# A change to a kernel

A Trainium2 kernel in raw Bass. Each change is traced through the code before it is run; then its result is given, and at the end why.

## The inputs

From the reference program:

~~~python
kernel_name = 'mk_audio_tower_d2_tok_audfeat512_r4_c8bde2'
~~~

The reference program's inputs, by name, type and shape:

~~~text
x: float32 [16, 750, 64]
L0_tok_W: float32 [128, 320]
L0_tok_b: float32 [128]
L0_tok_gamma: float32 [128]
L0_tok_beta: float32 [128]
L0_attn_Wg: float32 [384, 128]
L0_attn_bg: float32 [384]
L0_attn_Wlr: float32 [1, 128]
L0_attn_blr: float32 [1]
L0_attn_Wo: float32 [128, 128]
L0_attn_bo: float32 [128]
L0_ffn_gate_weight: float32 [128, 16]
L0_ffn_w1: float32 [16, 128, 128]
L0_ffn_b1: float32 [16, 128]
L0_ffn_w2: float32 [16, 128, 128]
L0_ffn_b2: float32 [16, 128]
L1_attn_video_embeds: float32 [64, 12, 128]
L1_attn_ln1_g: float32 [128]
L1_attn_ln1_b: float32 [128]
L1_attn_Wq: float32 [128, 128]
L1_attn_bq: float32 [128]
L1_attn_Wk: float32 [128, 128]
L1_attn_bk: float32 [128]
L1_attn_Wv: float32 [128, 128]
L1_attn_bv: float32 [128]
L1_attn_Wo: float32 [128, 128]
L1_attn_bo: float32 [128]
L1_attn_Wl: float32 [128, 128]
L1_attn_bl: float32 [128]
L1_attn_ln2_g: float32 [128]
L1_attn_ln2_b: float32 [128]
L1_attn_ln3_g: float32 [128]
L1_attn_ln3_b: float32 [128]
L1_ffn_gate_w: float32 [128, 8]
L1_ffn_gate_b: float32 [8]
L1_ffn_w1: float32 [8, 128, 256]
L1_ffn_b1: float32 [8, 256]
L1_ffn_w2: float32 [8, 256, 128]
L1_ffn_b2: float32 [8, 128]
~~~

## The kernel

This version passes the check below. Parts that the changes do not touch are left out, as marked.

~~~python
from contextlib import ExitStack
import numpy as np
import concourse.bass as bass
from concourse import mybir
ALU = mybir.AluOpType
ACT = mybir.ActivationFunctionType
F32 = mybir.dt.float32
BF16 = mybir.dt.bfloat16
AX_X = mybir.AxisListType.X
P = 128
B = 16
T_IN = 750
CTX = 5
T = T_IN - CTX + 1
C = 128
NC = 6
LAST = T - (NC - 1) * P
TP = NC * P
NCH = B * NC
PAIRS = B // 2
HALF_T = T // 2
EVEN = ((0, HALF_T + 1), (HALF_T + 1, HALF_T - 1))
GC = 3
GW = GC * P
# ... lines 25 to 29 left out
E1 = 8
NV = 64
FR = 12
NFREE = (384, T - 384)
EPS = 1e-5
def rows(c):
    return P if c < NC - 1 else LAST
class Ctx:
    pass
def phase_scope(nc, k):
# ... lines 40 to 42 left out
    def sb(name, shape, dt=F32):
        return stack.enter_context(nc.sbuf_tensor(name, shape, dt))
    def sem(name):
        taken.append(stack.enter_context(nc.semaphore(name)))
        return taken[-1]
# ... lines 48 to 52 left out
def conv_phase(nc, k):
    stack, sb, sem = phase_scope(nc, k)
    with stack:
# ... lines 56 to 58 left out
        RING = 3
        xh, xl = sb("c_xh", [P, RING, T_IN], F32R), sb("c_xl", [P, RING, T_IN], F32R)
# ... lines 61 to 68 left out
        conv_ps, conv_relu, stats = sem("conv_ps"), sem("conv_relu"), sem("conv_stats")
# ... lines 70 to 74 left out
        with nc.Block() as block:
# ... lines 76 to 124 left out
            def _(act):
# ... lines 126 to 139 left out
                for b in range(B):
                    if b + 2 < B:
                        high(b + 2)
                    for half in range(2):
                        act.wait_ge(conv_ps, 2 * b + half + 1)
                        at, wide = EVEN[half]
                        nc.scalar.activation(yT[:, b, at:at + wide], k.ps[:, b % 2 * 2 + half, 0:wide], ACT.Relu,
                                             bias=k.conv_b[:, 0:1]).then_inc(conv_relu, 1)
# ... lines 148 to 185 left out
        with nc.Block() as block:
# ... lines 187 to 190 left out
            def _(pool):
                for b in range(B):
                    pool.wait_ge(tr_ps, b + 1)
                    nc.gpsimd.tensor_scalar(yn[:, b % 2, 0:T], yT[:, b, :], bsc[:, 2:3], bsc[:, 3:4],
                                            ALU.mult, ALU.add).then_inc(yn_ready, 1)
            @block.vector
            def _(dve):
                def stats(b):
# ... lines 199 to 205 left out
                dve.wait_ge(counted, B)
            @block.tensor
            def _(pe):
                pe.sem_inc(tr_ps, 2)
# ... lines 210 to 219 left out
            def _(act):
                act.sem_inc(h_stored, 2)
                act.wait_ge(pads, 1)
                with act.Fori(0, PAIRS) as i:
                    for par in range(2):
# ... lines 225 to 229 left out
                        nc.scalar.activation(k.h[0:LAST, b, NC - 1, :],
                                             k.psf[0:LAST, o + 5 * P:o + 6 * P], ACT.Copy).then_inc(h_stored, 1)
def norm_phase(nc, k, tag, twice=False, shift=False):
    stack, sb, sem = phase_scope(nc, k)
    with stack:
# ... lines 235 to 239 left out
        with nc.Block() as block:
# ... lines 241 to 273 left out
            def _(act):
                act.wait_ge(chain, chain0 + 7)
                nc.scalar.activation(tmp[:, 2, :], tmp[:, 1, :], ACT.Sqrt, bias=k.eps[:, 0:1]).then_inc(rooted, 1)
                if twice:
                    act.wait_ge(chain, chain0 + 10)
                    nc.scalar.activation(tmp[:, 2, :], tmp[:, 3, :], ACT.Sqrt, bias=k.eps[:, 0:1]).then_inc(rooted, 1)
def over_pairs(eng, body):
# ... lines 281 to 286 stand in the diff
        self.xl = sb(tag + "xl", [P, 4, GC, P])
        self.xT = sb(tag + "xT", [P, 2, TP])
        self.normed, self.turned, self.moved = sem(tag + "normed"), sem(tag + "turned"), sem(tag + "moved")
    def norm(self, i, g, src):
        for j in range(GC):
            c = (g % 2) * GC + j
            at = i * (2 * NC) + ((g // 2) * NC + c)
# ... lines 294 to 313 left out
    def move(self, act, i, g, bank, scale=None, bias=None):
# ... lines 315 to 324 left out
def delta_phase(nc, k):
    stack, sb, sem = phase_scope(nc, k)
    with stack:
        BS = 16
        BIG = 2 * BS
# ... lines 330 to 332 left out
        xl = sb("d_xl", [P, 4, GC, P])
        yb = sb("yb", [P, 4, GC, P])
        xT = sb("d_xT", [P, 2, 2, TP])
# ... lines 336 to 379 left out
        def bc(row, n, w=P):
            return row[:, None, :].to_broadcast([P, n, w])
        def seq(t, par):
            return t[:, par * NC:(par + 1) * NC]
# ... lines 384 to 394 left out
        with nc.Block() as block:
            @block.vector
            def _(dve):
                def norm(i, g):
                    for j in range(GC):
                        c = (g % 2) * GC + j
                        at = i * (2 * NC) + ((g // 2) * NC + c)
# ... lines 402 to 469 left out
                def stats(i, par):
                    dve.wait_ge(h_ready, i * 4 + (2 * par + 2 + 4))
                    for c in range(NC):
                        at = i * (2 * NC) + (par * NC + c)
# ... lines 474 to 478 left out
                def body(i, p, before_last, last_pair):
                    q = 1 - p
                    more = not (before_last or last_pair)
                    for c in range(NC):
                        for par in range(2):
                            if c:
                                dve.wait_ge(r_ps, i * UP + ((c - 1) * 2 + par + 1))
                                nc.vector.tensor_tensor(R[:, par, :], kvl[:, p, par * NC + c, C:2 * C],
                                                        k.ps[:, par * 4, 0:P], ALU.subtract).then_inc(r_ready, 1)
                        for par in range(2):
                            dve.wait_ge(u_ps, i * 12 + (c * 2 + par + 1))
                            nc.vector.tensor_scalar(UU[:, par, P:2 * P], k.ps[:, par * 4, 0:P],
                                                    kvl[:, p, par * NC + c, 2 * C:2 * C + 1], None, ALU.mult)
                            nc.vector.tensor_copy(UU[:, par, 0:P], k.ps[:, par * 4, 0:P]).then_inc(u_ready, 1)
                        if c == 1 and not last_pair:
                            for par in range(2):
                                gram(i + 1, par)
                        if c in (3, 4) and more:
                            for g in (2 * c - 6, 2 * c - 5):
                                dve.wait_ge(turned, i * 4 + (g + 5))
                                norm(i + 2, g)
                    for par in range(2):
                        dve.wait_ge(m_ps, i * 2 + (par + 1))
                        nc.vector.tensor_tensor(bb[:, par, :], k.ps[:, par * 4, 0:P], k.bo0[:, :],
                                                ALU.add).then_inc(bb_ready, 1)
                    dve.wait_ge(bb_ready, i * 2 + 2)
                    for g in range(4):
                        par = g // 2
                        dve.wait_ge(y_ps, i * 4 + (g + 1))
                        dve.wait_ge(h_ready, i * 4 + (g + 1))
                        nc.vector.tensor_tensor(yb[:, g], k.ps[:, par * 4 + g % 2, 0:GW].rearrange("p (c t) -> p c t", t=P),
                                                bc(bb[:, par, :], GC), ALU.add).then_inc(yb_ready, 1)
                    if more:
                        part(i + 2, p, range(12))
                    if not last_pair:
                        levels(i + 1, False, p if more else None)
# ... lines 515 to 532 left out
            def _(pool):
# ... lines 534 to 545 left out
                def added(i):
# ... lines 547 to 559 left out
            def _(sp):
# ... lines 561 to 564 left out
                for i in range(PAIRS - 2):
# ... lines 566 to 568 left out
                    for b in range(P // BIG):
                        at = slice(b * BIG, (b + 1) * BIG)
# ... lines 571 to 584 left out
                    for b in range(P // BIG):
                        at = slice(b * BIG, (b + 1) * BIG)
                        sp.dma_start(D[at, :, at], k.blocks[1, b].rearrange("m j i -> j m i")).then_inc(db_out, 16)
            @block.scalar
            def _(act):
# ... lines 590 to 617 left out
                def body(i, p, before_last, last_pair):
                    q = 1 - p
                    for c in range(NC):
                        if c == 0 and not last_pair:
                            keys(i + 1, q)
                        for par in range(2):
                            act.wait_ge(sk_ps, i * 12 + (c * 2 + par + 1))
                            if c < NC - 1:
                                nc.scalar.activation(S[:, par, :], k.ps[:, par * 4 + 1, 0:P], ACT.Copy).then_inc(s_ready, 1)
                            else:
                                nc.scalar.activation(kvs[:, par, :], k.ps[:, par * 4 + 1, P:2 * P],
                                                     ACT.Copy).then_inc(kvs_ready, 1)
                        if c == 0 and not last_pair:
                            for par in range(2):
                                unit(par)
                    for par in range(2):
                        act.wait_ge(pt_ps, i * 2 + (par + 1))
                        nc.scalar.activation(PT[:, par, :], k.ps[:, par * 4, 0:P + 1], ACT.Copy).then_inc(pt_ready, 1)
                    for par in range(2):
                        act.wait_ge(m_ps, i * 2 + (par + 1))
                        nc.scalar.activation(M[:, par, :], k.ps[:, par * 4 + 1, 0:P], ACT.Copy).then_inc(m_ready, 1)
                    if not (before_last or last_pair):
                        keys_in(i + 2, p)
                    if not last_pair:
                        levels(i + 1)
# ... lines 643 to 654 left out
            def _(pe):
                def front(i, q, kind, x):
# ... lines 657 to 731 left out
                def body(i, p, before_last, last_pair):
# ... lines 733 to 790 left out
class ExpertOrder:
    TILES = 2 * E0 * CAP // P
    BATCHES = 6
    LEAD = 4
# ... lines 795 to 817 left out
    def parts(self, tile):
# ... lines 819 to 829 left out
    def front(self):
# ... lines 831 to 840 left out
    def units(self):
        out = []
        pieces, front = self.pieces(), self.front()
        N = len(pieces)
        ends = [lo + tile * P < E0 * CAP * (par + 1) == hi + tile * P for tile, par, lo, hi in pieces]
        parts = [2.5 if ends[(m + self.LEAD) % N] else 1 for m in range(N)]
        shares = [int(len(front) * sum(parts[:m]) / sum(parts)) for m in range(N)] + [len(front)]
        for at in range(self.LEAD - N, PAIRS * N):
# ... lines 849 to 872 left out
def expert_choice_phase(nc, k):
    stack, sb, sem = phase_scope(nc, k)
    with stack:
        F32R = mybir.dt.float32r
        HB = B // 2
        order = ExpertOrder()
        units = order.units()
        TILES = order.TILES
        HT = TILES * PAIRS // 2
# ... lines 882 to 905 left out
        gates = sb("gates", [P, 2 * HT])
# ... lines 907 to 912 left out
        lg_ps, lg_free, chain, expd = (sem(x) for x in ("lg_ps", "lg_free", "sm_chain", "sm_exp"))
# ... lines 914 to 918 left out
        t_ps, t_moved, hid_ps, hid_ready, o_ps, o_ready = (
# ... lines 920 to 933 left out
        with nc.Block() as block:
# ... lines 935 to 958 left out
            def _(dve):
                for i in range(HP):
                    for g in range(4):
# ... lines 962 to 964 left out
                        for j in range(GC):
                            at = chunk(i, g, j)
# ... lines 967 to 1013 left out
                for p, kind, x in units:
# ... lines 1015 to 1034 left out
                    elif kind == "added":
# ... lines 1036 to 1039 left out
                        if s == 0:
                            hh = k.h[:, b, 0:GC, :]
                            nc.vector.tensor_tensor(hh, hh, bank, ALU.add).then_inc(h_added, 1)
                        else:
                            hh = k.h[:, b, GC:NC - 1, :]
                            nc.vector.tensor_tensor(hh, hh, bank[:, 0:GC - 1, :], ALU.add)
                            hh = k.h[0:LAST, b, NC - 1, :]
# ... lines 1047 to 1080 left out
            def _(act):
                def normed(i, g):
                    act.wait_ge(nt.turned, (i - 1) * 4 + (g + 1))
                    act.wait_ge(kept[g], i * 16 * (1 + g % 2))
                    for j in range(GC):
                        at = chunk(i, g, j)
                        last = nc.scalar.activation(nt.xl[:, g, j, :], k.h[:, at // NC, at % NC, :], ACT.Identity,
                                                    bias=k.mean[:, at:at + 1], scale=k.rstd[:, at:at + 1])
                    last.then_inc(nt.normed, 1)
                def logits(i):
# ... lines 1091 to 1094 left out
                def exponent(hf):
                    act.wait_ge(chain, 5 * hf + 2)
                    part = z[:, hf * HCH:(hf + 1) * HCH, :]
                    nc.scalar.activation(part, part, ACT.Exp).then_inc(expd, 1)
# ... lines 1099 to 1272 left out
def video_phase(nc, k):
    stack, sb, sem = phase_scope(nc, k)
    with stack:
# ... lines 1276 to 1282 left out
        stats, rooted, chain, normed = sem("v_stats"), sem("v_root"), sem("v_chain"), sem("v_normed")
        vt_ps, vt_ready, k_ps, v_ps, laid, vd_ready = (
            sem(x) for x in ("vt_ps", "vt_ready", "vk_ps", "vv_ps", "v_laid", "vd_ready"))
        with nc.Block() as block:
# ... lines 1287 to 1318 left out
            def _(act):
# ... lines 1320 to 1322 left out
                nc.scalar.activation(vT[:, :], k.psf[:, 0:NC * P], ACT.Identity, scale=k.g1[:, 0:1],
                                     bias=k.b1n[:, 0:1]).then_inc(vt_ready, 1)
# ... lines 1325 to 1340 left out
def attention_phase(nc, k):
    stack, sb, sem = phase_scope(nc, k)
    with stack:
# ... lines 1344 to 1357 left out
        tree, summed, rd_ready, w_ready, a_ps, a_ready, o_ps, o_ready = (
            sem(x) for x in ("tree", "summed", "rd_ready", "aw_ready", "a_ps", "a_ready", "ao_ps", "ao_ready"))
        logged = sem("logged")
        ST = 2 * NC
# ... lines 1362 to 1379 left out
        with nc.Block() as block:
# ... lines 1381 to 1417 left out
            def _(act):
                def norm(i, g):
                    for j in range(GC):
                        c = (g % 2) * GC + j
                        at = i * ST + (g // 2) * NC + c
# ... lines 1423 to 1471 left out
            def _(pool):
                for n in range(NCH):
                    e, m = eb[:, n % 4], wide(n)
                    if n >= 2:
                        pool.wait_ge(summed, n - 1)
                    for s in range(3):
                        pool.wait_ge(e_ready, 3 * n + s + 1)
                        v = s * FB
                        nc.gpsimd.tensor_tensor(t1[:, n % 2, 0:m, 2 * s:2 * s + 2].rearrange("p t v -> p v t"),
                                                e[:, v:v + 2, 0:m], e[:, v + 2:v + 4, 0:m], ALU.add).then_inc(tree, 1)
            @block.tensor
            def _(pe):
# ... lines 1484 to 1492 left out
                for n in range(NCH + 5):
                    a = n - 4
                    logits, values = n < NCH, 0 <= a < NCH
# ... lines 1496 to 1536 left out
                    if 0 <= o < NCH:
# ... lines 1538 to 1540 left out
                        elif before:
                            pe.wait_ge(q_ready, before[0] * 4 + before[1] + 1)
                        elif o:
                            pe.wait_ge(o_ready, o)
                        nc.tensor.matmul(k.ps[:, 7, 0:P], ones[:, :], bo3[:, :], start=True, stop=False)
                        nc.tensor.matmul(k.ps[:, 7, 0:P], aT[:, o % 2, :], k.wo1[:, :],
                                         start=False, stop=True).then_inc(o_ps, 1)
# ... lines 1548 to 1554 stand in the diff
    def pair(self, last_pair):
        out = []
# ... lines 1557 to 1575 stand in the diff
    def bank(self, n):
        return (n + len(self.PROLOGUE)) % 4
    def vectors(self, pieces):
        return sum(kind in self.BY_VECTOR for kind, _, _ in pieces)
    def filled(self, i, n):
        return i * len(self.steady) + (len(self.PROLOGUE) + n + 1)
    def emptied(self, i, n, by_vector, last_pair=False):
        pieces = self.PROLOGUE + self.of(last_pair)[:n + 1]
        v, steady_v = self.vectors(pieces), self.vectors(self.steady)
        if by_vector:
            return i * steady_v + v
        return i * (len(self.steady) - steady_v) + (len(pieces) - v)
    def find(self, kind, x, par, last_pair=False):
        return next(n for n, (k, y, u) in enumerate(self.of(last_pair)) if (k, y) == (kind, x) and u // E1 == par)
def tail_phase(nc, k):
    stack, sb, sem = phase_scope(nc, k)
    with stack:
        F32R = mybir.dt.float32r
        order = TailOrder()
        PRO = len(order.PROLOGUE)
# ... lines 1596 to 1604 stand in the diff
        wl1 = sb("t_wl1", [P, C])
        stats = sb("t_stats", [P, 3, NC, 6])
        nv = sb("t_nv", [P, 4, NC])
        mean, rstd = sb("t_mean", [P, 3, NC]), sb("t_rstd", [P, 3, NC])
        lg, l2, pr, oh0, oh1 = (sb("t_" + x, [P, NC, E1]) for x in ("lg", "l2", "pr", "oh0", "oh1"))
        mx, pm = sb("t_mx", [P, 2, NC]), sb("t_pm", [P, NC])
        wt = sb("t_wt", [P, 2, P])
        minus_half = sb("t_minus_half", [P, NC])
        wT = sb("t_wT", [NC * E1, P])
        full, free, freed, o_ps, added = (sem(x) for x in ("t_full", "t_free", "t_freed", "t_o_ps", "t_added"))
        w_split, wl_ready, normed_o, normed_x = (sem(x) for x in ("t_w_split", "t_wl", "t_normed_o", "t_normed_x"))
# ... lines 1616 to 1621 stand in the diff
        b2 = k.b2_1[:].rearrange("p c d -> p (c d)")
        def bc(row):
            return row[:, None, :].to_broadcast([P, GC, P])
        def seq(i, q):
            return i * 2 + q
        def nth(i, q, each, n):
            return i * (2 * each) + (q * each + n)
# ... lines 1629 to 1632 left out
        def filled(i, kind, x, q):
            return order.filled(i, piece(kind, x, q))
        def emptied(i, kind, x, q):
            n = piece(kind, x, q)
            if n < 0:
                done = order.PROLOGUE[:n + PRO + 1]
                v = order.vectors(done)
                return v if kind in order.BY_VECTOR else len(done) - v
            return order.emptied(i, n, kind in order.BY_VECTOR)
        def group(ap):
            return ap.rearrange("p (c t) -> p c t", t=P)
        def bank_of(kind, x, q):
            return order.bank(piece(kind, x, q))
        with nc.Block() as block:
# ... lines 1647 to 1657 stand in the diff
                def norm_out(i, q):
                    for c in range(NC):
                        last = nc.vector.bn_stats(stats[:, 2, c, :], k.big[:, seq(i, q), c, :])
                    last.then_inc(small, 1)
# ... lines 1662 to 1667 left out
                def linear_sum(i, q):
                    for g in range(2):
                        dve.wait_ge(full, filled(i, "lin", g, q))
                        nc.vector.tensor_tensor(ol[:, g * GC:(g + 1) * GC, :],
                                                group(k.ps[:, bank_of("lin", g, q), 0:GW]), bc(k.bl), ALU.add).then_inc(freed, 1)
                    dve.wait_ge(freed, emptied(i, "lin", 1, q))
                    for c in range(NC):
                        last = nc.vector.bn_stats(stats[:, 0, c, :], ol[:, c, :])
                    last.then_inc(small, 1)
                def variance(i, q, w, n):
                    me, ve, mo, vo = (stats[:, w, :, x] for x in (1, 2, 4, 5))
                    dve.wait_ge(small, nth(i, q, SMALL, n))
                    nc.vector.tensor_tensor(nv[:, 0, :], me, mo, ALU.add)
                    nc.vector.tensor_tensor(nv[:, 1, :], me, mo, ALU.subtract)
                    nc.vector.tensor_tensor(nv[:, 2, :], ve, vo, ALU.add).then_inc(small, 1)
                    dve.wait_ge(small, nth(i, q, SMALL, n + 1))
                    nc.vector.tensor_scalar(mean[:, w, :], nv[:, 0, :], 0.5, None, ALU.mult)
                    nc.vector.tensor_tensor(nv[:, 3, :], nv[:, 1, :], nv[:, 1, :], ALU.mult)
                    nc.vector.tensor_scalar(nv[:, 2, :], nv[:, 2, :], 1.0 / C, EPS, ALU.mult, ALU.add).then_inc(small, 1)
                    dve.wait_ge(small, nth(i, q, SMALL, n + 2))
                    nc.vector.scalar_tensor_tensor(out=nv[:, 1, :], in0=nv[:, 3, :], scalar=0.25,
                                                   in1=nv[:, 2, :], op0=ALU.mult, op1=ALU.add).then_inc(varied, 1)
                    dve.wait_ge(rooted, nth(i, q, 3, ROOT[w]))
                def norm_sum(i, q):
# ... lines 1692 to 1694 left out
                    dve.wait_ge(small, nth(i, q, SMALL, 7))
                    for c in range(NC):
                        last = nc.vector.tensor_scalar(ol[:, c, :], ol[:, c, :], rstd[:, 0, c:c + 1],
                                                       mean[:, 0, c:c + 1], ALU.mult, ALU.add)
                        if c % GC == GC - 1:
                            last.then_inc(timed, 1)
# ... lines 1701 to 1715 stand in the diff
                            last.then_inc(normed_x, 1)
                prio = k.prio[:, None, :].to_broadcast([P, NC, E1])
                def wide(a):
                    return a[:, :, None].to_broadcast([P, NC, E1])
                def rank(i, q):
                    n = [0]
                    def link(ins):
                        n[0] += 1
                        ins.then_inc(ranked, 1)
                        dve.wait_ge(ranked, nth(i, q, RANKS, n[0]))
                    dve.wait_ge(full, filled(i, "logits", 0, q))
                    nc.vector.tensor_tensor(lg[:], k.ps[:, bank_of("logits", 0, q), 0:NC * E1].rearrange("p (c e) -> p c e", e=E1),
                                            k.gate_b[:, None, :].to_broadcast([P, NC, E1]), ALU.add).then_inc(freed, 1)
                    dve.wait_ge(freed, emptied(i, "logits", 0, q))
# ... lines 1730 to 1740 left out
                def weigh(i, q):
                    n = [RANKED]
                    def link(ins):
                        n[0] += 1
                        ins.then_inc(ranked, 1)
                        dve.wait_ge(ranked, nth(i, q, RANKS, n[0]))
                    dve.wait_ge(expd, nth(i, q, 1, 1))
                    dve.wait_ge(ranked, nth(i, q, RANKS, RANKED))
                    link(nc.vector.tensor_scalar(pm[:], mx[:, 0, :], 1.0, None, ALU.add))
                    link(nc.vector.reciprocal(mx[:, 1, :], pm[:]))
                    link(nc.vector.tensor_tensor(mx[:, 0, :], mx[:, 0, :], mx[:, 1, :], ALU.mult))
                    link(nc.vector.tensor_tensor(l2[:], oh1[:], wide(mx[:, 0, :]), ALU.mult))
                    link(nc.vector.tensor_tensor(pr[:], oh0[:], wide(mx[:, 1, :]), ALU.mult))
                    link(nc.vector.tensor_tensor(wt[:, q % 2, 0:NC * E1].rearrange("p (c e) -> p c e", e=E1), l2[:], pr[:],
# ... lines 1755 to 1761 stand in the diff
                        dve.wait_ge(full, order.filled(i, n))
                        nc.vector.tensor_tensor(hh, hh, group(k.ps[:, order.bank(n), 0:GW]), ALU.add).then_inc(freed, 1)
# ... lines 1764 to 1791 stand in the diff
                            norm_tokens(i, par + 1)
                        if e == 6 and not last_pair:
                            norm_out(i, par + 2)
                        if e == 7 and front:
                            rank(i, par + 1)
                        if u:
# ... lines 1798 to 1803 stand in the diff
                linear_sum(0, 0)
                norm_sum(0, 0)
# ... lines 1806 to 1813 stand in the diff
                    pool.wait_ge(varied, nth(i, q, 3, ROOT[w]))
                    nc.gpsimd.tensor_tensor(rstd[:, w, :], nv[:, 1, :], minus_half[:], ALU.pow).then_inc(rooted, 1)
                def front(i, q, first=False):
                    if first:
                        pool.wait_ge(w_split, 1)
                        pool.wait_ge(normed_o, 2)
                        nc.gpsimd.tensor_tensor(w1l[:], k.w1_1[:], w1h[:].bitcast(F32), ALU.subtract).then_inc(w_split, 1)
                    root(i, q, 0)
                    for g in range(2):
                        t = ol[:, g * GC:(g + 1) * GC, :]
                        pool.wait_ge(timed, nth(i, q, 2, g + 1))
                        nc.gpsimd.tensor_tensor(t, t, bc(k.g3), ALU.mult).then_inc(scaled, 1)
                        pool.wait_ge(scaled, nth(i, q, 4, 2 * g + 1))
                        nc.gpsimd.tensor_tensor(t, t, bc(k.b3n), ALU.add).then_inc(scaled, 1)
                    root(i, q, 1)
# ... lines 1829 to 1835 stand in the diff
                        root(i, 2, 2)
                        front(i, 2)
                        root(i, 3, 2)
                nc.gpsimd.memset(wt[:], 0.0).then_inc(zeroed, 1)
# ... lines 1840 to 1844 left out
                over_pairs(pool, body)
            @block.scalar
            def _(act):
                def empty(i, q, kind, x, bank):
                    if kind == "turn_o":
                        nc.scalar.activation(oT[x], k.ps[:, bank, 0:GW], ACT.Identity, scale=k.g2c[:, 0:1],
# ... lines 1851 to 1857 stand in the diff
                def body(i, last_pair):
                    for n, (kind, x, u) in enumerate(order.of(last_pair)):
                        if kind in order.BY_VECTOR:
# ... lines 1861 to 1866 stand in the diff
                        if x == 0:
                            act.wait_ge(o_ps, i * U + (u + 1))
# ... lines 1869 to 1883 stand in the diff
                def room(i, n, last_pair):
                    if n >= 4:
                        by_vector = order.of(last_pair)[n - 4][0] in order.BY_VECTOR
# ... lines 1887 to 1893 stand in the diff
                        for j in range(GC):
                            last = nc.tensor.transpose(k.ps[:, bank, j * P:(j + 1) * P], ol[:, x * GC + j, :], k.ident[:, :])
                    elif kind == "lin":
                        pe.wait_ge(free, emptied(i, "turn_o", x, q))
# ... lines 1898 to 1900 left out
                    elif kind == "turn_x":
                        pe.wait_ge(normed_x, nth(i, q, 2, x + 1))
                        for j in range(GC):
                            last = nc.tensor.transpose(k.ps[:, bank, j * P:(j + 1) * P], xl[:, x, j, :], k.ident[:, :])
                    elif kind == "logits":
# ... lines 1906 to 1912 stand in the diff
                    e = u % E1
# ... lines 1914 to 1927 stand in the diff
                        bank = order.bank(n)
                        room(i, n, last_pair)
                        if kind == "hidden":
                            f, s = divmod(x, 2)
                            g, w = par * 2 + s, NFREE[s]
                            if e == 0 and f == 0:
                                pe.wait_ge(split, nth(i, par, 2, s + 1))
                            ps = k.ps[:, bank, 0:w]
                            nc.tensor.matmul(ps, w1h[:, 2 * e + f, :], xh[:, g, 0:w], start=True, stop=False)
                            nc.tensor.matmul(ps, w1h[:, 2 * e + f, :], xlo[:, g, 0:w], start=False, stop=False)
                            nc.tensor.matmul(ps, w1l[:, 2 * e + f, :], xh[:, g, 0:w],
                                             start=False, stop=True).then_inc(full, 1)
                        elif kind == "wT":
                            pe.wait_ge(ranked, nth(i, par, RANKS, RANKS))
                            nc.tensor.transpose(k.ps[:, bank, 0:P], wt[:, par, :], k.ident[:, :]).then_inc(full, 1)
                        elif kind == "bias":
# ... lines 1944 to 1949 stand in the diff
                            if u:
                                output(i, u - 1, last_pair)
                    output(i, U - 1, last_pair)
                pe.sem_inc(o_ps, 2)
                pe.wait_ge(wl_ready, 1)
                for n, (kind, x, _) in enumerate(order.PROLOGUE):
                    if n >= 4:
                        prior = order.PROLOGUE[n - 4]
# ... lines 1958 to 1964 stand in the diff
        def sb(name, shape, dt=F32):
            return ctx.enter_context(nc.sbuf_tensor(name, shape, dt))
        k.out = out
        k.xT = a["xT"]
        k.ps = ctx.enter_context(nc.psum_tensor("banks", [P, 8, 512], F32))[:]
        k.psf = k.ps.rearrange("p b n -> p (b n)")
# ... lines 1971 to 1978 left out
        k.norm_chain, k.norm_rooted = (
            ctx.enter_context(nc.semaphore(x)) for x in ("norm_chain", "norm_rooted"))
        k.norm_past = (0, 0)
        k.stale = []
        first, rest = [], []
        def load(name, shape, dram, group=rest, dt=F32):
# ... lines 1985 to 1992 left out
        def col(name, src, group=rest):
            return load(name, [P, 1], a[src].rearrange("(p a) -> p a", a=1), group)
        def row(name, src, lo=0, n=C):
# ... lines 1996 to 1999 left out
        k.ident = load("ident", [P, P], a["ident"], first)
# ... lines 2001 to 2022 left out
        k.video = load("video", [P, NC, C], a["video"].rearrange("(c p) d -> p c d", p=P))
# ... lines 2024 to 2043 left out
        k.w1_1 = load("w1_1", [P, 2 * E1, P], a["L1_ffn_w1T"])
        k.w2_1 = load("w2_1", [P, 2 * E1, C], a["L1_ffn_w2"].rearrange("e (f p) d -> p (e f) d", p=P))
        k.b1_1 = load("b1_1", [P, 2 * E1], a["L1_ffn_b1T"])
        block_diagonal = [(k.b2_1[c * E1:(c + 1) * E1, c, :], a["L1_ffn_b2"]) for c in range(NC)]
        k.first_loads, k.rest_loads = first, rest
        k.zeroed_loads = block_diagonal + [(k.gate0[:, 0:E0], a["L0_ffn_gate_weight"])]
# ... lines 2050 to 2055 stand in the diff
        delta_phase(nc, k)
        norm_phase(nc, k, "n1", shift=True)
        expert_choice_phase(nc, k)
        norm_phase(nc, k, "n2", twice=True, shift=True)
        with ExitStack() as att:
            k.big = att.enter_context(nc.sbuf_tensor("o_all", [P, B, NC, C], F32))
# ... lines 2062 to 2118 left out
~~~

## The check

Each version is built for the chip and then run in the instruction-level simulator with its race detector on. The run must end, and the outputs must be finite and agree with the reference within bounds. A version can fail by a data race, a semaphore race, a deadlock, NaN or inf, wrong values, a read of memory that it has not written, or a refusal by the build. The simulator fills memory that was never written with NaN and refuses most reads of bytes that still belong to an earlier tile.

## Change 1, to the kernel above

~~~diff
--- before.py
+++ after.py
@@ -281,6 +281,11 @@
     with eng.Fori(0, PAIRS - 1) as i:
         body(i, False)
     body(PAIRS - 1, True)
+def first_then_pairs(eng, body):
+    body(0, False, True)
+    with eng.Fori(1, PAIRS - 1) as i:
+        body(i, False, False)
+    body(PAIRS - 1, True, False)
 class NormTranspose:
     def __init__(self, nc, k, tag, sb, sem):
         self.nc, self.k = nc, k
@@ -1548,7 +1553,7 @@
 class TailOrder:
     PROLOGUE = [("turn_o", 0, 0), ("turn_o", 1, 0), ("lin", 0, 0), ("lin", 1, 0), ("turn_x", 0, 0), ("turn_x", 1, 0),
                 ("logits", 0, 0)]
-    BY_VECTOR = ("lin", "logits", "bias")
+    BY_VECTOR = ("lin", "logits", "bias", "back")
     def __init__(self):
         self.steady, self.ending = self.pair(False), self.pair(True)
         assert len(self.steady) % 4 == 0
@@ -1557,19 +1562,22 @@
         for u in range(2 * E1):
             par, e = divmod(u, E1)
             front = not (last_pair and par)
-            out += [("hidden", x, u) for x in range(4)]
+            out += [("hidden", x, u) for x in range(2)]
+            if e == 0:
+                out.append(("wT", 0, u))
+            if e == 7 and front:
+                out.append(("logits", 0, u))
+            out += [("hidden", x, u) for x in range(2, 4)]
             if e == 0 and front:
                 out += [("turn_o", g, u) for g in range(2)]
             if e == 1 and front:
                 out += [("lin", g, u) for g in range(2)]
             if e == 2:
-                out.append(("wT", 0, u))
+                out += [("back", g, u) for g in range(2)]
             if e == 3:
                 out += [("bias", g, u) for g in range(2)]
             if e in (5, 6) and front:
                 out.append(("turn_x", e - 5, u))
-            if e == 7 and front:
-                out.append(("logits", 0, u))
         return out
     def of(self, last_pair):
         return self.ending if last_pair else self.steady
@@ -1596,9 +1604,12 @@
         w1h, w1l = sb("t_w1h", [P, 2 * E1, P], F32R), sb("t_w1l", [P, 2 * E1, P], F32R)
         xh, xlo = sb("t_xh", [P, 4, GW], F32R), sb("t_xlo", [P, 4, GW], F32R)
         xl = sb("t_xl", [P, 2, GC, P])
-        xT = sb("t_xT", [P, 4, GW])
+        xT = sb("t_xT", [P, 2, GW])
         ol = sb("t_ol", [P, NC, P])
-        hx = sb("t_hx", [P, NC, P])
+        wtb = sb("t_wtb", [P, 2, NC, P])
+        sums = sb("t_sums", [P, 2, TP])
+        blank = sb("t_blank", [P, 2])
+        parts = k.video[:].rearrange("p c d -> p (c d)")
         room = [t[:].rearrange("p e f -> p (e f)") for t in (k.w1_0, k.w2_0)]
         gb = [r[:, 0:2 * TP].rearrange("p (f t) -> p f t", f=2) for r in room]
         oT = [r[:, 2 * TP:2 * TP + GW] for r in room]
@@ -1616,6 +1627,9 @@
         small, varied, rooted, timed, scaled, summed, split = (
             sem(x) for x in ("t_small", "t_varied", "t_rooted", "t_timed", "t_scaled", "t_summed", "t_split"))
         ranked, expd, zeroed, halved = sem("t_ranked"), sem("t_expd"), sem("t_zeroed"), sem("t_halved")
+        gates_out, gates_in = sem("t_gates_out"), [sem(f"t_gates_in{q}") for q in range(2)]
+        folded = sem("t_folded")
+        MORE = E1 - 1
         U = 2 * E1
         SMALL, RANKS, RANKED = 10, 18, 12
         ROOT = (2, 3, 1)
@@ -1647,11 +1661,32 @@
             @block.sync
             def _(sp):
                 clear_stale(sp, k)
-                for b in range(B):
-                    sp.wait_ge(added, E1 * (b + 1) + 2)
+                def store(b):
+                    i, par = divmod(b + 1, 2)
+                    if i < PAIRS:
+                        last_pair = i == PAIRS - 1
+                        sp.wait_ge(freed, order.emptied(i, order.find("back", 1, par, last_pair), True, last_pair))
+                    else:
+                        sp.wait_ge(freed, order.emptied(PAIRS - 1, len(order.ending) - 1, True, True) + 2)
                     sp.dma_start(k.out[b, 0:T - LAST, :].rearrange("(c p) d -> p c d", p=P),
                                  k.h[:, b, 0:NC - 1, :]).then_inc(k.stored, 16)
                     sp.dma_start(k.out[b, T - LAST:T, :], k.h[0:LAST, b, NC - 1, :]).then_inc(k.stored, 16)
+                for b in range(B):
+                    i, par = divmod(b, 2)
+                    last_pair = i == PAIRS - 1
+                    gates = k.gates[b % 2]
+                    sp.wait_ge(free, order.emptied(i, order.find("wT", 0, par, last_pair), False, last_pair))
+                    sp.dma_start(gates, wT[:]).then_inc(gates_out, 16)
+                    sp.wait_ge(gates_out, 16 * (b + 2))
+                    for e in range(E1):
+                        n = b * E1 + e
+                        if n >= 2:
+                            sp.wait_ge(added, n + 1)
+                        row = gates.rearrange("(c e) t -> e c t", e=E1)[e]
+                        sp.dma_start(wtb[:, n % 2], row.partition_broadcast(P)).then_inc(gates_in[n % 2], 16)
+                        if e == 5 and b:
+                            store(b - 1)
+                store(B - 1)
                 sp.wait_ge(k.stored, 32 * B)
             @block.vector
             def _(dve):
@@ -1701,15 +1736,16 @@
                 def norm_tokens(i, q):
                     for g in range(2):
                         dve.wait_ge(scaled, nth(i, q, 4, 2 * g + 2))
-                        nc.vector.tensor_tensor(hx[:, g * GC:(g + 1) * GC, :], k.h[:, seq(i, q), g * GC:(g + 1) * GC, :],
-                                                ol[:, g * GC:(g + 1) * GC, :], ALU.add).then_inc(summed, 1)
+                        hh = k.h[:, seq(i, q), g * GC:(g + 1) * GC, :]
+                        nc.vector.tensor_tensor(hh, hh, ol[:, g * GC:(g + 1) * GC, :], ALU.add).then_inc(summed, 1)
                     dve.wait_ge(summed, nth(i, q, 2, 2))
+                    nc.vector.memset(nv[:, 3, :], 0.0)
                     for c in range(NC):
-                        last = nc.vector.bn_stats(stats[:, 1, c, :], hx[:, c, :])
+                        last = nc.vector.bn_stats(stats[:, 1, c, :], k.h[:, seq(i, q), c, :])
                     last.then_inc(small, 1)
                     variance(i, q, 1, 8)
                     for c in range(NC):
-                        last = nc.vector.tensor_scalar(xl[:, c // GC, c % GC, :], hx[:, c, :],
+                        last = nc.vector.tensor_scalar(xl[:, c // GC, c % GC, :], k.h[:, seq(i, q), c, :],
                                                        mean[:, 1, c:c + 1], rstd[:, 1, c:c + 1],
                                                        ALU.subtract, ALU.mult)
                         if c % GC == GC - 1:
@@ -1755,7 +1791,6 @@
                                                  ALU.add))
                     assert n[0] == RANKS
                 def bias(i, q, last_pair):
-                    dve.wait_ge(added, i * U + (q * E1 + 2 + 2))
                     for g in range(2):
                         hh = k.h[:, seq(i, q), g * GC:(g + 1) * GC, :]
                         n = order.find("bias", g, q, last_pair)
@@ -1764,28 +1799,57 @@
                 def gated(i, u, last_pair):
                     par, e = divmod(u, E1)
                     dve.wait_ge(o_ps, i * U + (u + 3))
+                    dve.wait_ge(gates_in[u % 2], i * (8 * U) + 16 * (u // 2 + 1))
                     if e:
-                        dve.wait_ge(added, i * U + (u + 2))
-                    if e == 2:
-                        dve.wait_ge(freed, order.emptied(i, order.find("bias", 1, par, last_pair), True, last_pair))
-                    for c in range(NC):
-                        n = rows(c)
-                        o = 2048 + (u % 2) * 1024 + c * P
-                        hh = k.h[0:n, seq(i, par), c, :]
-                        last = nc.vector.scalar_tensor_tensor(out=hh, in0=k.psf[0:n, o:o + P],
-                                                              scalar=wt[0:n, par, c * E1 + e:c * E1 + e + 1],
-                                                              in1=hh if e else hx[0:n, c, :], op0=ALU.mult, op1=ALU.add)
+                        dve.wait_ge(folded, i * (2 * MORE) + (par * MORE + e))
+                    acc = sums[:, par]
+                    gate = wtb[:, u % 2].rearrange("p c t -> p (c t)")
+                    for s in range(2):
+                        at = slice(s * GW, s * GW + NFREE[s])
+                        last = nc.vector.tensor_tensor(parts[:, at] if e else acc[:, at],
+                                                       k.ps[:, 4 + u % 2 * 2 + s, 0:NFREE[s]], gate[:, at], ALU.mult)
                     last.then_inc(added, 1)
-                def body(i, last_pair):
+                    if e:
+                        dve.wait_ge(added, i * U + (u + 3))
+                        for s in range(2):
+                            at = slice(s * GW, s * GW + NFREE[s])
+                            last = nc.vector.tensor_tensor(acc[:, at], acc[:, at], parts[:, at], ALU.add)
+                        last.then_inc(folded, 1)
+                def returned(b, i, n, last_pair, biased):
+                    dve.wait_ge(freed, biased)
+                    bank = group(k.ps[:, order.bank(n), 0:GW])
+                    dve.wait_ge(full, order.filled(i, n))
+                    hh = k.h[:, b, 0:GC, :]
+                    nc.vector.tensor_tensor(hh, hh, bank, ALU.add).then_inc(freed, 1)
+                    bank = group(k.ps[:, order.bank(n + 1), 0:GW])
+                    dve.wait_ge(full, order.filled(i, n + 1))
+                    hh = k.h[:, b, GC:NC - 1, :]
+                    nc.vector.tensor_tensor(hh, hh, bank[:, 0:GC - 1, :], ALU.add)
+                    hh = k.h[0:LAST, b, NC - 1, :]
+                    nc.vector.tensor_tensor(hh, hh, bank[0:LAST, GC - 1, :], ALU.add).then_inc(freed, 1)
+                def back(i, par, last_pair, first):
+                    n = order.find("back", 0, par, last_pair)
+                    if first and par == 0:
+                        for g in range(2):
+                            dve.wait_ge(full, order.filled(i, n + g))
+                            nc.vector.memset(blank[:, g:g + 1], 0.0).then_inc(freed, 1)
+                    elif par:
+                        returned(seq(i, 0), i, n, last_pair,
+                                 order.emptied(i, order.find("bias", 1, 0, last_pair), True, last_pair))
+                    else:
+                        returned(seq(i, -1), i, n, last_pair, order.emptied(i, -1, True) - 1)
+                def body(i, last_pair, first):
                     for u in range(U):
                         par, e = divmod(u, E1)
                         front = not (last_pair and par)
-                        if e == 1:
+                        if e == 0:
                             weigh(i, par)
-                            if front:
-                                linear_sum(i, par + 1)
+                        if e == 1 and front:
+                            linear_sum(i, par + 1)
                         if e == 2 and front:
                             norm_sum(i, par + 1)
+                        if e == 2:
+                            back(i, par, last_pair, first)
                         if e == 3:
                             bias(i, par, last_pair)
                         if e == 4 and front:
@@ -1798,6 +1862,7 @@
                             gated(i, u - 1, last_pair)
                     gated(i, U - 1, last_pair)
                 dve.sem_inc(added, 2)
+                dve.sem_inc(folded, 1)
                 dve.wait_ge(zeroed, 1)
                 nc.vector.tensor_tensor(wl1[:], k.wl[:], k.ident[:], ALU.add).then_inc(wl_ready, 1)
                 norm_out(0, 0)
@@ -1806,8 +1871,11 @@
                 norm_tokens(0, 0)
                 norm_out(0, 1)
                 rank(0, 0)
-                over_pairs(dve, body)
-                dve.wait_ge(added, B * E1 + 2)
+                first_then_pairs(dve, body)
+                end = len(order.ending)
+                returned(B - 1, PAIRS - 1, end, True,
+                         order.emptied(PAIRS - 1, order.find("bias", 1, 1, True), True, True))
+                dve.wait_ge(freed, order.emptied(PAIRS - 1, end - 1, True, True) + 2)
             @block.gpsimd
             def _(pool):
                 def root(i, q, w):
@@ -1829,7 +1897,7 @@
                     for g in range(2):
                         x = q % 2 * 2 + g
                         pool.wait_ge(free, emptied(i, "turn_x", g, q))
-                        nc.gpsimd.tensor_tensor(xlo[:, x], xT[:, x], xh[:, x].bitcast(F32), ALU.subtract).then_inc(split, 1)
+                        nc.gpsimd.tensor_tensor(xlo[:, x], xT[:, g], xh[:, x].bitcast(F32), ALU.subtract).then_inc(split, 1)
                 def body(i, last_pair):
                     front(i, 1)
                     if not last_pair:
@@ -1851,7 +1919,7 @@
                                              bias=k.b2c[:, 0:1]).then_inc(free, 1)
                     elif kind == "turn_x":
                         at = q % 2 * 2 + x
-                        nc.scalar.activation(xT[:, at], k.ps[:, bank, 0:GW], ACT.Copy)
+                        nc.scalar.activation(xT[:, x], k.ps[:, bank, 0:GW], ACT.Copy)
                         nc.scalar.activation(xh[:, at], k.ps[:, bank, 0:GW], ACT.Copy).then_inc(free, 1)
                     elif kind == "wT":
                         nc.scalar.activation(wT[:], k.ps[0:NC * E1, bank, 0:P], ACT.Copy).then_inc(free, 1)
@@ -1861,6 +1929,8 @@
                             continue
                         par, e = divmod(u, E1)
                         act.wait_ge(full, order.filled(i, n))
+                        if kind == "wT":
+                            act.wait_ge(gates_out, i * 32 + (par * 16 + 16))
                         if kind != "hidden":
                             empty(i, par + 1, kind, x, order.bank(n))
                             continue
@@ -1869,15 +1939,19 @@
                         f, s = divmod(x, 2)
                         nc.scalar.activation(gb[u % 2][:, f, s * GW:s * GW + NFREE[s]], k.ps[:, order.bank(n), 0:NFREE[s]],
                                              ACT.Relu, bias=k.b1_1[:, 2 * e + f:2 * e + f + 1]).then_inc(free, 1)
-                        if x == 3 and e == 0:
-                            act.wait_ge(ranked, nth(i, par, RANKS, RANKED))
-                            nc.scalar.activation(mx[:, 0, :], pm[:], ACT.Exp).then_inc(expd, 1)
+                        if x == 3 and e == E1 - 1 and not (last_pair and par):
+                            exponent(i, par + 1)
+                def exponent(i, q):
+                    act.wait_ge(ranked, nth(i, q, RANKS, RANKED))
+                    nc.scalar.activation(mx[:, 0, :], pm[:], ACT.Exp).then_inc(expd, 1)
+                act.sem_inc(gates_out, 16)
                 nc.scalar.preload_act_table_set("exp_and_others")
                 nc.scalar.activation(w1h[:], k.w1_1[:], ACT.Copy).then_inc(w_split, 1)
                 for n, (kind, x, _) in enumerate(order.PROLOGUE):
                     if kind not in order.BY_VECTOR:
                         act.wait_ge(full, n + 1)
                         empty(0, 0, kind, x, n % 4)
+                exponent(0, 0)
                 over_pairs(act, body)
             @block.tensor
             def _(pe):
@@ -1887,7 +1961,7 @@
                         pe.wait_ge(freed if by_vector else free, order.emptied(i, n - 4, by_vector, last_pair))
                     else:
                         pe.wait_ge(free, order.emptied(i, -1, False))
-                        pe.wait_ge(freed, order.emptied(i, -1, True) - (n < 3))
+                        pe.wait_ge(freed, order.emptied(i, -1, True) - (n < 1))
                 def fill(i, q, kind, x, bank):
                     if kind == "turn_o":
                         pe.wait_ge(normed_o, nth(i, q, 2, x + 1))
@@ -1906,7 +1980,7 @@
                         pe.wait_ge(free, emptied(i, "turn_x", 1, q))
                         for c in range(NC):
                             last = nc.tensor.matmul(k.ps[:, bank, c * E1:(c + 1) * E1],
-                                                    xT[:, q % 2 * 2 + c // GC, (c % GC) * P:(c % GC + 1) * P],
+                                                    xT[:, c // GC, (c % GC) * P:(c % GC + 1) * P],
                                                     k.gate1[:, :], start=True, stop=True)
                     last.then_inc(full, 1)
                 def output(i, u, last_pair):
@@ -1914,14 +1988,21 @@
                     done = max(n for n, (kind, _, v) in enumerate(order.of(last_pair)) if kind == "hidden" and v == u)
                     pe.wait_ge(free, order.emptied(i, done, False, last_pair))
                     pe.wait_ge(added, i * U + (u + 1))
-                    for c in range(NC):
+                    for s in range(2):
+                        w = NFREE[s]
+                        for f in range(2):
+                            last = nc.tensor.matmul(k.ps[:, 4 + u % 2 * 2 + s, 0:w], k.w2_1[:, 2 * e + f, :],
+                                                    gb[u % 2][:, f, s * GW:s * GW + w], start=(f == 0), stop=(f == 1))
+                    last.then_inc(o_ps, 1)
+                def turn_back(par, x, bank):
+                    acc = sums[:, par]
+                    for j in range(GC):
+                        c = x * GC + j
                         n = rows(c)
-                        o = 2048 + (u % 2) * 1024 + c * P
-                        for f in range(2):
-                            last = nc.tensor.matmul(k.psf[0:n, o:o + P], gb[u % 2][:, f, c * P:c * P + n],
-                                                    k.w2_1[:, 2 * e + f, :], start=(f == 0), stop=(f == 1))
-                    last.then_inc(o_ps, 1)
-                def body(i, last_pair):
+                        last = nc.tensor.transpose(k.ps[0:n, bank, j * P:(j + 1) * P], acc[:, c * P:c * P + n],
+                                                   k.ident[:, :])
+                    last.then_inc(full, 1)
+                def body(i, last_pair, first):
                     pieces = order.of(last_pair)
                     for n, (kind, x, u) in enumerate(pieces):
                         par, e = divmod(u, E1)
@@ -1944,6 +2025,12 @@
                             pe.wait_ge(free, order.emptied(i, order.find("wT", 0, par, last_pair), False, last_pair))
                             nc.tensor.matmul(k.ps[:, bank, 0:GW], wT[:, :], b2[:, x * GW:(x + 1) * GW],
                                              start=True, stop=True).then_inc(full, 1)
+                        elif kind == "back":
+                            if first and par == 0:
+                                nc.tensor.transpose(k.ps[:, bank, 0:P], k.ident[:, :], k.ident[:, :]).then_inc(full, 1)
+                            else:
+                                pe.wait_ge(folded, i * (2 * MORE) + (par * MORE + 1))
+                                turn_back(1 - par, x, bank)
                         else:
                             fill(i, par + 1, kind, x, bank)
                         if n + 1 == len(pieces) or pieces[n + 1][2] != u:
@@ -1958,7 +2045,12 @@
                         pe.wait_ge(freed if prior[0] in order.BY_VECTOR else free, emptied(0, prior[0], prior[1], 0))
                     fill(0, 0, kind, x, n % 4)
                 pe.wait_ge(w_split, 2)
-                over_pairs(pe, body)
+                first_then_pairs(pe, body)
+                end = len(order.ending)
+                pe.wait_ge(free, order.emptied(PAIRS - 1, end - 1, False, True))
+                pe.wait_ge(folded, B * MORE + 1)
+                for x in range(2):
+                    turn_back(1, x, order.bank(end + x))
 def audio_tower(nc, a, out):
     k = Ctx()
     with ExitStack() as ctx:
@@ -2050,6 +2142,7 @@
         k.identb = sb("identb", [P, P], BF16)
         k.xs = nc.dram_tensor("xs", (B * T, C), F32, kind="Internal").ap()
         k.blocks = nc.dram_tensor("blocks", (2, 4, 12, 32, 32), F32, kind="Internal").ap()
+        k.gates = nc.dram_tensor("token_gates", (2, NC * E1, P), F32, kind="Internal").ap()
         k.lists = nc.dram_tensor("lists", (2, 2, E0 * (B // 2) * CAP), F32, kind="Internal").ap()
         conv_phase(nc, k)
         norm_phase(nc, k, "n0")
~~~

### Trace

1. Hunks in order.
- `first_then_pairs`: body 0, `Fori(1, PAIRS - 1)`, last body.
- `TailOrder`: new kind "back" in `BY_VECTOR`; wT moves to e=0 and logits earlier in e=7, each after hidden 1.
- Tiles: xT halved, hx gone; wtb, sums, blank new; `parts` lies over `k.video`.
- Semaphores gates_out, gates_in[2], folded.
- SP: `store`, a gate round trip through DRAM, broadcast loads.
- `norm_tokens` works in `k.h`; memset of `nv[:, 3]`.
- `bias` loses its wait; `gated` becomes product plus fold in sums; `returned` and `back` are new.
- Pool and Activation index xT by g or x; Exp moves to e=7.
- PE: `room` offset, `output` transposed into banks 4..7, `turn_back`, drain; `k.gates` DRAM.

2. Piece counts. Per pair there are 64 hidden, and per parity wT 1, turn_o 2, lin 2, back 2, bias 2, turn_x 2, logits 1, which is 12. 64 + 24 = 88, and 88 % 4 = 0, so the assert holds. The ending has 88 - 7 = 81. Vector pieces are 14 per pair, in piece order lin, lin, back, back, bias, bias, logits. VectorE runs linear_sum at e=1, back at e=2, bias at e=3, rank at e=7: the same order, so `emptied` counts truthfully. Activation walks `order.of` itself.

3. Is `- (n < 1)` right? Steady u=15 ends hidden 0, hidden 1, logits, hidden 2, hidden 3. Piece 0 reuses the bank of hidden 1 (covered by `free`), and piece 1 that of logits, which needs the full `freed`. At i=0 the prologue's last four are lin 1, turn_x 0, turn_x 1, logits; piece 0 takes bank 3 from lin 1, and freed >= 3 - 1 = 2 covers both lin. Closed.

4. Exp and weigh cycle? PE issues logits(u=15) after hidden 1; its bank was hidden 3 of u=14. VectorE's rank at u=15 comes before gated(14), so it needs only logits. Activation's x=0 wait is o_ps >= i*16+16; o_ps starts at 2, so outputs 0..13, which PE issued by the end of u=14. Exp after x=3 waits for ranked 12; weigh at next e=0 waits for expd and gives six links, 18 = RANKS; wT then goes. For the first pair `exponent(0, 0)` stands after the prologue, and rank(0,0) needs only prologue pieces. No cycle.

5. Gate round trip. `act.sem_inc(gates_out, 16)` makes 16. For b=0 Activation waits for 16, then writes wT; SP waits for `free`, writes DRAM, waits for 32. For b=1 Activation waits for 32, which is the b=0 DMA landed, so wT is not overwritten under it. b=15: SP waits for 16*17 = 272, the initial 16 plus 16 DMAs. No DMA increment can come before the Activation increment, since it follows wT.
The Trainium skill's DMA page says that only the full 16 means landed and that one queue does not order dependent DMAs; the wait between the DRAM write and the broadcast read is there. Reuse of `k.gates[b % 2]`: before b+2, SP waited on `added` into b+1, whose gated steps followed every gates_in of b. Ordered.

6. wtb slots. n waits for added >= n+1; added starts at 2, so gated 0..n-2 is done and slot n%2 is free. gates_in[p] gains 16*8 = 128 per pair; the wait is `i * (8 * U) + 16 * (u // 2 + 1)`, 128i plus 16..128. n+2 is issued only after n was consumed, so increments from two loads do not mix. Row c*8+e of wT is rearranged to [c, t], matching columns c*128+t of sums.

7. Does the fold race? gated(u), e>0, waits for folded >= 14i + 7par + e. Folded starts at 1, so e-1 folds of this sequence are done, and `parts` and acc are settled. The fold waits for added >= 16i+u+3, its own product. e=0 overwrites acc: sums[0] was turned at u=10 of the previous pair, sums[1] at u=2 of this pair, and VectorE waited on `full` in `returned` for both. Columns 0..383 and 384..745 are written; turn_back's last chunk reads 640..745. `k.video` is loaded for an earlier phase, and no printed tail line reads it as video data.

8. PSUM of output. `output(u)` writes banks 4+2(u%2)+s of width 384 or 362, within one bank; added >= 16i+u+1 means gated(u-2) has read them. The operands w2_1 [P, C] and gb [P, w] give [channel, token]. turn_back transposes [128, n] to [n, 128]; `returned` reads only rows 0:LAST of the last chunk. Each operand is legal for its engine.

9. back waits. par=0, i=1: folded >= 15, all 14 folds of pair 0. par=1: 14i+8, the seven folds of parity 0, made by gated(7) at VectorE u=8, before u=10. `returned` for seq(i,-1) waits for 14i+3-1, past the previous bias since only logits follows it. In pair 0 the dummy transposes raise `full` and the blank memsets raise `freed`, so counts stay in step. i*2-1 starts at 1 in the loop. Final drain: folded >= 16*7+1 = 113; the banks of pieces 77 and 78 are hidden ones, covered by `free`.

10. `k.h` in place. norm_tokens adds, waits on summed, then bn_stats reads; bias and back follow on VectorE, back after a `freed` wait. The memset of `nv[:, 3]` comes after the former variance saw rooted, and variance rewrites that row before its next read; Pool reads row 1 only. Removing bias's `added` wait is sound, as gated no longer writes h. The store of b waits for the second back of that sequence; b=0 gives pair 0, par 1; b=15 gives the drain's +2. SP's e=5 store needs VectorE only at u=2, or u=10, so no cycle.

11. xT with two slots. The next turn_x overwrites after rank saw logits, and PE's e=0 hidden waited on both `split` counts before it issued that turn_x, so Pool's reads are over. xh keeps four slots.

12. Space. Removed 3072 + 3072 B; added 6144 + 6144 + 8 B: about 6 KiB more per partition. The total cannot be formed, since many tiles are left out.

13. Weighing. Bank rotation, counters, first and last pairs all close. The riskiest new access is the gate load through DRAM, closed by `sp.wait_ge(gates_out, 16 * (b + 2))` and by `added, n + 1`. What remains open is the space total and the unprinted `piece`. The forecast is that the version passes.

Verdict before the run: it passes the check (chance of passing: 80 in 100).

### Result

The version passed the check. It also gave the right result on a Trainium2 chip.

## Why change 1 passed

A near version failed with a semaphore race:

~~~text
SemaphoreRace: PE (I-24727) increments semaphore 242:t_full from 24 to 25 and is not ordered after Activation (I-24139)'s wait for it >= 22, which can be met by PE (I-24717) (incremented it to 22) and also by this update: on hardware the wait may pass after either.
~~~

From that version to this one (the hunks that bear on the fault; 4 others are left out):

~~~diff
--- before.py
+++ after.py
@@ -1609,4 +1609,5 @@
         wtb = sb("t_wtb", [P, 2, NC, P])
         sums = sb("t_sums", [P, 2, TP])
+        blank = sb("t_blank", [P, 2])
         parts = k.video[:].rearrange("p c d -> p (c d)")
         room = [t[:].rearrange("p e f -> p (e f)") for t in (k.w1_0, k.w2_0)]
@@ -1824,5 +1831,7 @@
                     n = order.find("back", 0, par, last_pair)
                     if first and par == 0:
-                        dve.sem_inc(freed, 2)
+                        for g in range(2):
+                            dve.wait_ge(full, order.filled(i, n + g))
+                            nc.vector.memset(blank[:, g:g + 1], 0.0).then_inc(freed, 1)
                     elif par:
                         returned(seq(i, 0), i, n, last_pair,
@@ -2019,5 +2028,5 @@
                         elif kind == "back":
                             if first and par == 0:
-                                pe.sem_inc(full, 1)
+                                nc.tensor.transpose(k.ps[:, bank, 0:P], k.ident[:, :], k.ident[:, :]).then_inc(full, 1)
                             else:
                                 pe.wait_ge(folded, i * (2 * MORE) + (par * MORE + 1))
~~~

The place most easily broken is "back" at u=2 of the first pair, where nothing exists to turn yet but the counts must advance. The kernel issues `nc.tensor.transpose(k.ps[:, bank, 0:P], k.ident[:, :], k.ident[:, :]).then_inc(full, 1)`.

The near version wrote `pe.sem_inc(full, 1)`. With 7 prologue pieces, u=0 holds pieces 0..6, u=1 holds 7..12, and u=2 holds hidden 13..16 and then back 17. Hidden 1 is piece 14 and brings `full` to 7 + 14 + 1 = 22; back 17 brings it to 25. These are the message's numbers.

The rule comes from the message and the PSUM page of the Trainium skill: a sequencer increment waits only for dispatch of earlier engine work, not completion. It could land while the hidden matmuls run and help meet Activation's wait for 22. An increment attached to the transpose fires on its completion, and the skill says that matmuls complete in program order.

On VectorE, `dve.sem_inc(freed, 2)` became two memsets on `blank`, each after a wait on `full`, with attached increments. The old form need not have raced likewise: `linear_sum` at u=1 had already waited with `dve.wait_ge(freed, emptied(i, "lin", 1, q))`, which orders it after the earlier increments of `freed`.

The trace in hindsight. Step 9 came nearest to the fault: it says of pair 0 that "the dummy transposes raise `full` and the blank memsets raise `freed`, so counts stay in step". That closes the counts, but not why an engine instruction carries the increment here, and step 13 ranked the DRAM gate load as riskiest instead. The pass settles for this build the space sum that step 12 could not form, and the unprinted `piece` on which step 13 left a doubt. The recounts agree: 88 and 81 pieces, 14 vector pieces per pair, 272 for `gates_out`, 113 for `folded`, 6152 B of growth.

To carry over. Where a placeholder keeps a semaphore count in step on a queue with matmuls in flight, check that its increment is attached to an engine instruction, since a bare sequencer increment can pass earlier matmuls that count on the same semaphore.
